# A change to a kernel

A Trainium2 kernel in raw Bass. Each change is traced through the code before it is run; then its result is given, and at the end why.

## The inputs

The reference program's inputs, by name, type and shape:

~~~text
x: float32 [1, 128, 256]
ctx_1024: float32 [1, 12544, 256]
mask_BxSxS2_bf0: bool [1, 128, 12544]
L0_xattn_Wq: float32 [256, 256]
L0_xattn_bq: float32 [256]
L0_xattn_Wk: float32 [256, 256]
L0_xattn_bk: float32 [256]
L0_xattn_Wv: float32 [256, 256]
L0_xattn_bv: float32 [256]
L0_attn_Wqvk: float32 [256, 768]
L0_attn_Wo: float32 [256, 256]
L0_ffn_w_gate: float32 [768, 256]
L0_ffn_w_up: float32 [768, 256]
L0_ffn_w_down: float32 [256, 768]
~~~

## The kernel

This version passes the check below. Parts that the changes do not touch are left out, as marked.

~~~python
import concourse.bass as bass
from concourse import mybir
from contextlib import ExitStack
H = 16
HD = 16
D = H * HD
Q = 128
SK = 12544
F = 768
P = 128
DC = D // P
KT = SK // P
T = 7
NB = KT // T
BK = T * P
HK = BK // 2
HT = H // DC
PR = H // 2
SLOTS = 3
STRIDE = SLOTS + 1
SR = 96
VW = HD + 1
TILE_ROWS = P // 4
PAIR_ROWS = P // 2
MAX_ROWS = (32, 96)
NG = H // 2
PIECES = 4
UP = (4, 4, 6)
NU = len(UP)
ORDER = [(t, a) for m in range(DC) for t in range(T) for a in range(m * PR // DC, (m + 1) * PR // DC)]
GROUPS = [ORDER[g + sum(UP[:w]):g + sum(UP[:w + 1])] for g in range(0, T * PR, sum(UP)) for w in range(NU)]
UNITS = len(GROUPS)
HU = UNITS // DC
SLOTS_P = 2 * NU
WHOLE = 2
RAW = PR // 2
V_TILES = [range(t, min(t + 2, T)) for t in range(0, T, 2)]
NV = len(V_TILES)
PROJECTIONS = (("k", 0, 0), None, ("v", 0), None, ("k", 0, 1), None, ("v", 1), None,
               ("k", 1, 0), None, ("v", 2), None, ("k", 1, 1), None, ("v", 3), None)
ROOT_GUESS = 1597463007.0
LEAST = -3.0e38
MAGIC = 12582912.0
TILE_PARTS = (slice(0, 1), slice(1, 3), slice(3, 6))
EPS = 1e-5
BIG = -float(2 ** 60)
BLOCK = 32
FT = F // P
FH = F // 2
LAG = NG // 2
PREPARE_SLOT = 9
WARM_FIRST = 9
WARM_OPEN = 2
WARM_FOLD = 23
WARM_PASS = 5
WARM_SELF = (0, 0, 0, 1)
WARM = (14, 10, 7, 8, 9, 13, 6, 2)
def perceiver_layer(nc: bass.Bass, x_d, ctx_d, maskn_d, maskt_d, wqn_d, wqr_d, bqn_d, bqr_d, wk_d, bk_d, wv_d, bv_d,
                    wqvk_d, wo_d, wgate_d, wup_d, wdown_d, eye_d, headmask_d, pairmask_d, causal_d, out_d):
    f32, f32r, bf16 = mybir.dt.float32, mybir.dt.float32r, mybir.dt.bfloat16
    i32, u8 = mybir.dt.int32, mybir.dt.uint8
    ALU, ACT, AX = mybir.AluOpType, mybir.ActivationFunctionType, mybir.AxisListType
    k_hi_d = nc.dram_tensor("k_hi_scratch", [NB, DC, P, BK], f32, kind="Internal").ap()
    k_lo_d = nc.dram_tensor("k_lo_scratch", [NB, DC, P, BK], f32, kind="Internal").ap()
    v_d = nc.dram_tensor("v_scratch", [NB, P, T * H * VW], f32, kind="Internal").ap()
    with ExitStack() as stack_of_contexts:
        enter = stack_of_contexts.enter_context
        def sb(name, shape, dt=f32):
            return enter(nc.sbuf_tensor(name, shape, dt))
        def sem(name):
            return enter(nc.semaphore(name))
        early = sb("early", [P, 2 * DC * BK + 3 * BK + 2 * T * H * VW])
        ctx_t = early[:, 0:DC * BK]
        staged = early[:, DC * BK:DC * BK + BK].bitcast(bf16).rearrange("p (b h k) -> p b h k", b=2, h=2)
        running_at, o2 = DC * BK + BK, DC * BK + BK + H * HK // 2
        running = early[:, running_at:o2].bitcast(bf16).rearrange("p (h k) -> p h k", h=H)
        v_new = early[:, o2:o2 + 2 * T * H * VW].rearrange("p (b t h w) -> p b t h w", b=2, t=T, h=H)
        WN = 3 * DC * F
        w_raw = early[:, 0:WN]
        late = early[:, WN:WN + 4096]
        ctx_bufs = (ctx_t, sb("ctx_b", [P, DC * BK])[:, :])
# ... lines 82 to 136 left out
        ps_a = enter(nc.psum_tensor("ps_a", [P, 7, 512], f32))
        ps_k = enter(nc.psum_tensor("ps_k", [P, 512], f32))
        ps_v = ps_a[:, 6, :]
        UNIT_BANK = [sum(UP[:n]) // 2 for n in range(NU)]
        attended = ps_k[:, :]
        ps_x = ps_a[:, 4, :]
        flipped_banks = (ps_a[:, 4, :], ps_a[:, 5, :], ps_v, ps_k[:, :])
        wk_in, wv_in, w_high, eyes_set = sem("wk_in"), sem("wv_in"), sem("w_high"), sem("eyes_set")
        x_in, eye_in, wqn_in, bq_in, masks_in, rows_in = (
# ... lines 146 to 153 left out
        hi_stored = [[sem(f"hi_stored{i}{m}") for m in range(DC)] for i in range(2)]
        lo_stored = [sem(f"lo_stored{m}") for m in range(DC)]
        v_stored = [sem(f"v_stored{i}") for i in range(2)]
        stack_in = [[sem(f"stack_in{i}{m}") for m in range(DC)] for i in range(2)]
# ... lines 158 to 164 left out
        k_projected, v_projected, v_evacuated = (sem(n) for n in ("k_projected", "v_projected", "v_evacuated"))
        hi_ready, lo_ready = sem("hi_ready"), sem("lo_ready")
        rounded, stack_split = sem("rounded"), sem("stack_split")
        max_scored, max_taken = sem("max_scored"), sem("max_taken")
# ... lines 169 to 210 left out
        def first_piece(tile, n):
            c, half = n % 2, slice(n // 2 * HK, (n // 2 + 1) * HK)
            return tile[:, c, half]
        def group_heads(u):
            m, e, n = u // 4, u // 2 % 2, u % 2
            rows = ((2, 3), (0, 1)) if n == 0 else ((0, 1), (2, 3))
            return [[(j, m * HT + 2 * j + e) for j in part] for part in rows]
        def copied_rows(u):
            return running[:, 2 * (u ^ 1):2 * (u ^ 1) + 2, :]
        def pair_scores(u, w):
            bank = w * (2 + 2 * (u % 2))
            return ps_a[:, bank:bank + 2, 0:HK]
        def cell(u, k, ab):
            if UP[u % NU] == 4:
                return ab, k
            if ab == 0:
                return (1, k) if k < 2 else (0, k - 2)
            return (2, k) if k < 4 else (1, k - 2)
        def max_rows(ab, part):
            row, a = MAX_ROWS[ab], part * PR // 2
            return (q_stack[row:row + 1, a:a + PR // 2, ab, :],
                    ps_a[row:row + 1, 3 + 2 * part:5 + 2 * part, :].rearrange("p n (a b q) -> p (n a) b q", a=2, b=2)[:, :, ab, :])
        def split_first(s, m):
            return m == 0 or isinstance(s, int) and s < WHOLE
        def low_keys_done(s, m, n):
            if isinstance(s, int) and s < WHOLE:
                return (s * DC + m) * 2 + n + 1
            return s * 2 + WHOLE * 2 + n + 1
        def scored_in(slot):
            u = slot // 2
            return (1, u + LAG) if u < LAG else (0, u - LAG)
        block = enter(nc.Block())
        @block.sync
        def _(sp):
            sp.dma_start(x0[:], x_d).then_inc(x_in, 16)
            sp.dma_start(eye[:], eye_d).then_inc(eye_in, 16)
            sp.dma_start(w_kv[:, 0:DC * D], wk_d.rearrange("p c n -> p (c n)")).then_inc(wk_in, 16)
            for n in range(2):
                half = slice(n * HK, (n + 1) * HK)
                sp.dma_start(ctx_t.rearrange("p (c k) -> p c k", c=DC)[:, :, half], ctx_d[0][:, :, half]).then_inc(first_in[n], 16)
            sp.dma_start(w_kv[:, DC * D:], wv_d.rearrange("p c n -> p (c n)")).then_inc(wv_in, 16)
            sp.dma_start(wqn[:], wqn_d).then_inc(wqn_in, 16)
            sp.dma_start(bk[:], bk_d).then_inc(bk_in, 16)
            sp.dma_start(bqn[:], bqn_d).then_inc(bq_in, 16)
            sp.dma_start(head_mask[:], headmask_d).then_inc(masks_in, 16)
            for n in range(2):
                blocks = slice(n * NB // 2, (n + 1) * NB // 2)
                sp.dma_start(mask_all.rearrange("p (b k) -> p b k", b=NB)[:, blocks, :],
                             maskn_d[blocks].rearrange("b p k -> p b k")).then_inc(mask_all_in[n], 16)
            sp.dma_start(causal[:], causal_d).then_inc(causal_in, 16)
            sp.wait_ge(row_mask_clear, 1)
            for slot in range(1, STRIDE):
                sp.dma_start(row_mask[slot::STRIDE, 0:2], pairmask_d[0:2 * HD, :]).then_inc(rows_in, 16)
            sp.dma_start(row_mask[SLOTS::STRIDE, 2:4], pairmask_d[0:2 * HD, :]).then_inc(rows_in, 16)
            sp.dma_start(ctx_bufs[1], ctx_d[1]).then_inc(ctx_in[1], 16)
            sp.dma_start(bv[:], bv_d).then_inc(bv_in, 16)
            sp.dma_start(wqvk[:], wqvk_d).then_inc(attn_w_in, 16)
            sp.dma_start(wo[:], wo_d).then_inc(attn_w_in, 16)
            def load(s, par):
                sp.wait_ge(ctx_split, (s - 1) * PIECES)
                sp.dma_start(ctx_bufs[par], ctx_d[s]).then_inc(ctx_in[par], 16)
            def store_keys(s, par, m):
                sp.wait_ge(hi_ready, (s * DC + m + 1) * 2)
                sp.dma_start(k_hi_d[s, m], k_hi[:, par, m, :].bitcast(f32)).then_inc(hi_stored[par][m], 16)
                if split_first(s, m):
                    sp.wait_ge(lo_ready, low_keys_done(s, m, 1))
                    sp.dma_start(k_lo_d[s, m], k_lo[:, m, :].bitcast(f32)).then_inc(lo_stored[m], 16)
            def store_values(s, par):
                sp.wait_ge(v_evacuated, s * NV + NV)
                sp.dma_start(v_d[s], v_new[:, par].rearrange("p t h w -> p (t h w)")).then_inc(v_stored[par], 16)
            def move(s, par):
                load(s + 2, par)
                store_keys(s, par, 0)
                store_keys(s, par, 1)
                store_values(s, par)
            for s in range(WHOLE):
                move(s, s)
            with sp.Fori(2, NB // 2) as i:
                for par in range(2):
                    move(i * 2 - 2 + par, par)
            def load_keys(b, par, m):
                for slot in range(1, STRIDE):
                    src = (k_lo_d if slot == 2 and split_first(b, m) else k_hi_d)[b, m]
                    sp.dma_start(k_stack[slot::STRIDE, par, m * PR // 2:(m + 1) * PR // 2, :].bitcast(f32),
                                 src.rearrange("(p r) k -> r p k", r=2 * HD)).then_inc(stack_in[par][m], 16)
            def load_values(b, par):
                sp.dma_start(v_in[:, par * T * H * VW:(par + 1) * T * H * VW], v_d[b]).then_inc(v_back[par], 16)
            def wait_keys_stored(b):
                for m in range(DC):
                    sp.wait_ge(hi_stored[b][m], 16)
                    sp.wait_ge(lo_stored[m], 16 * (b + 1))
            wait_keys_stored(0)
            for m in range(DC):
                load_keys(0, 0, m)
            for par in range(2):
                for m in range(DC):
                    store_keys(NB - 2 + par, par, m)
                store_values(NB - 2 + par, par)
            sp.wait_ge(w_split, 2)
            sp.wait_ge(q_spread, 8)
            sp.wait_ge(v_stored[0], 16)
            load_values(0, 0)
            wait_keys_stored(1)
            sp.wait_ge(consts_set, 9)
            for m in range(DC):
                load_keys(1, 1, m)
            sp.wait_ge(v_stored[1], 16)
            load_values(1, 1)
            for m in range(DC):
                for par in range(2):
                    sp.wait_ge(hi_stored[par][m], 16 * NB // 2)
                sp.wait_ge(lo_stored[m], 16 * (WHOLE if m else NB))
            for par in range(2):
                sp.wait_ge(v_stored[par], 16 * NB // 2)
            sp.wait_ge(hi_ready, NB * DC * 2)
            sp.wait_ge(row_max_ready, NB + 1)
            sp.dma_start(w_raw[:, 0:DC * F], wup_d).then_inc(ffn_w_in, 16)
            sp.dma_start(w_raw[:, DC * F:2 * DC * F], wgate_d).then_inc(ffn_w_in, 16)
            sp.dma_start(w_raw[:, 2 * DC * F:], wdown_d).then_inc(ffn_w_in, 16)
            with sp.Fori(1, NB // 2) as i:
                for par in range(2):
                    b = i * 2 + par
                    for m in range(DC):
                        sp.wait_ge(scored, (b - 2) * UNITS + (m + 1) * HU)
                        load_keys(b, par, m)
                    sp.wait_ge(prob_slots_free, (b - 1) * UNITS + SLOTS_P)
                    load_values(b, par)
            sp.wait_ge(out_stored, 16)
        @block.gpsimd
        def _(pool):
            fills = ((zeros_b[:], 0.0),
                     (v_new.rearrange("p b t h w -> p (b t h) w")[:, :, HD:VW], 1.0),
                     (ones_c[:], 1.0), (magic[:, 0:1], MAGIC), (magic[:, 1:2], -MAGIC), (magic[:, 2:3], EPS),
                     (k_stack[:, 0, 0:PR // 2, :].bitcast(f32), 1.0),
                     (k_stack[:, 0, PR // 2:, :].bitcast(f32), 1.0))
            for n, (fill, value) in enumerate(fills[:-2]):
                nc.gpsimd.memset(fill, value).then_inc(consts_set, 1)
                pool.wait_ge(consts_set, n + 1)
            def split_context(s, par, first):
                for n in range(PIECES):
                    pool.wait_ge(ctx_hi_ready, s * PIECES + n + 1)
                    if not first:
                        pool.wait_ge(run_taken, (s - 2) * NG + LAG + 2 * n)
                    c, half = n // 2, slice(n % 2 * HK, (n % 2 + 1) * HK)
                    nc.gpsimd.tensor_tensor(ctx_lo[:, par, c, half], ctx_bufs[par][:, c * BK:(c + 1) * BK][:, half],
                                            ctx_hi[:, par, c, half].bitcast(f32), ALU.subtract).then_inc(ctx_split, 1)
            def load_rows(s, par, first):
                if not first:
                    pool.wait_ge(mask_in[par], (s - par) * 8)
                    pool.wait_ge(max_scored, (s - 1) * NG)
                pool.dma_start(mask_b[:, par, :], maskn_d[s].bitcast(u8)).then_inc(mask_in[par], 16)
            def spread_queries(ab):
                nc.gpsimd.tensor_scalar(q_stack[:, :, ab, :], qr, row_mask[:, ab:ab + 1], 1.0, ALU.mult,
                                        ALU.mult).then_inc(q_spread, 1)
                nc.gpsimd.tensor_scalar(qh, qr, row_mask[:, 2 + ab:3 + ab], 1.0, ALU.mult, ALU.mult).then_inc(q_spread, 1)
                pool.wait_ge(q_spread, 4 * ab + 1)
                nc.gpsimd.tensor_scalar(q_stack[:, :, ab, :], q_stack[:, :, ab, :].bitcast(f32), row_mask[:, 4:5], 1.0,
                                        ALU.mult, ALU.mult).then_inc(q_spread, 1)
                pool.wait_ge(q_spread, 4 * ab + 3)
                nc.gpsimd.tensor_tensor(q_stack[:, :, ab, :], q_stack[:, :, ab, :].bitcast(f32), qh,
                                        ALU.add).then_inc(q_spread, 1)
                pool.wait_ge(q_spread, 4 * ab + 4)
# ... lines 373 to 392 left out
                load_rows(i * 2 + 1, 1, False)
            pool.wait_ge(v_projected, NB * NV)
            pool.wait_ge(ctx_split, NB * PIECES)
            nc.gpsimd.memset(k_stack[:, 1, :, :].bitcast(f32), 1.0).then_inc(consts_set, 1)
            pool.wait_ge(max_scored, NB * NG)
            for b in range(2):
                pool.wait_ge(mask_in[b], NB * 8)
                pool.dma_start(mask_b[:, b, :], maskt_d[b].bitcast(u8)).then_inc(mask_t_in[b], 16)
            with pool.Fori(1, NB // 2) as i:
                for par in range(2):
                    b = i * 2 + par
                    pool.wait_ge(mask_t_in[par], i * 16)
                    pool.wait_ge(scored, (b - 1) * UNITS)
                    pool.dma_start(mask_b[:, par, :], maskt_d[b].bitcast(u8)).then_inc(mask_t_in[par], 16)
        @block.scalar
        def _(act):
            def high_piece(s, par, n):
                c, half = n // 2, slice(n % 2 * HK, (n % 2 + 1) * HK)
                act.wait_ge(ctx_in[par], s * 8 + par * 8)
                nc.scalar.copy(ctx_hi[:, par, c, half], ctx_bufs[par][:, c * BK:(c + 1) * BK][:, half]).then_inc(ctx_hi_ready, 1)
            def root(nth):
                act.wait_ge(variance_ready, nth)
                nc.scalar.activation(small[:, 2:3], stats[:, 9:10], ACT.Sqrt, bias=magic[:, 2:3]).then_inc(root_ready, 1)
            def high_weights(part, arrived):
                act.wait_ge(arrived, 16)
                nc.scalar.copy(w_hi[:, part].rearrange("p c n -> p (c n)"),
                               w_kv[:, part * DC * D:(part + 1) * DC * D]).then_inc(w_high, 1)
            act.wait_ge(consts_set, 6)
            nc.scalar.activation(stats[:, 20:21], magic[:, 0:1], ACT.Sqrt)
            act.wait_ge(eye_in, 16)
            nc.scalar.copy(eye_4.rearrange("p (n s) -> p n s", s=STRIDE),
                           eye[:, :].unsqueeze(2).to_broadcast([P, P, STRIDE])).then_inc(eye_spread, 1)
            root(1)
            nc.scalar.activation(stats[:, 21:22], magic[:, 1:2], ACT.Exp)
            high_weights(0, wk_in)
            for n in range(PIECES):
                act.wait_ge(first_in[n // 2], 16)
                nc.scalar.copy(first_piece(ctx_hi[:, 0], n), first_piece(ctx_bufs[0].rearrange("p (c k) -> p c k", c=DC), n)
                               ).then_inc(ctx_hi_ready, 1)
            high_weights(1, wv_in)
            act.wait_ge(bk_in, 16)
            def evacuate_keys(s, par, m, n, first):
                act.wait_ge(k_projected, (s * DC + m) * 2 + n + 1)
                if not first and n == 0:
                    act.wait_ge(hi_stored[par][m], (s - par) * 8)
                keys = k_hi[:, par, m, n * HK:(n + 1) * HK]
                nc.scalar.activation(keys if first or m == 0 else keys.bitcast(f32), ps_k[:, 0:HK], ACT.Identity,
                                     bias=bk[:, m:m + 1]).then_inc(hi_ready, 1)
            def evacuate_values(s, par, k):
                act.wait_ge(v_projected, s * NV + k + 1)
                tiles = V_TILES[k]
                nc.scalar.copy(v_new[:, par, tiles[0]:tiles[-1] + 1, :, 0:HD],
                               ps_v[:, 0:len(tiles) * D].rearrange("p (t h d) -> p t h d", t=len(tiles), h=H)
                               ).then_inc(v_evacuated, 1)
            def copy_scores(s, u):
                act.wait_ge(max_scored, s * NG + u + 1)
                if isinstance(s, int) and s == 0:
                    nc.scalar.copy(copied_rows(u), pair_scores(u, 0)).then_inc(run_taken, 1)
                else:
                    act.wait_ge(run_taken, s * NG + u - 1)
                    nc.scalar.copy(staged[:, u % 2], pair_scores(u, 0)).then_inc(max_copied, 1)
            def evacuate(s, par, first=False, ahead=2):
                if not (isinstance(s, int) and s < 2):
                    act.wait_ge(max_scored, (s - 1) * NG)
                    act.wait_ge(v_stored[par], (s - par) * 8)
                for slot, work in enumerate(PROJECTIONS):
                    if first and slot == PREPARE_SLOT:
                        act.wait_ge(causal_in, 16)
                        nc.scalar.copy(causal_b[:], causal[:]).then_inc(eyes_set, 1)
                    if slot % 2:
                        continue
                    if work[0] == "v":
                        evacuate_values(s, par, work[1])
                        if first and work[1] == 0:
                            nc.scalar.mul(big_eye[:], eye[:], BIG).then_inc(eyes_set, 1)
                            nc.scalar.copy(eye_b[:], eye[:]).then_inc(eyes_set, 1)
                        if first and work[1] == 1:
                            high_piece(1, 1, 0)
                            high_piece(1, 1, 1)
                            act.wait_ge(q_projected, 2)
                            nc.scalar.copy(qr.rearrange("p a q -> p (a q)"),
                                           ps_a[:, 4:6, :].rearrange("p a n -> p (a n)")).then_inc(q_copied, 1)
                            high_piece(1, 1, 2)
                            high_piece(1, 1, 3)
                    else:
                        evacuate_keys(s, par, work[1], work[2], isinstance(s, int) and s < 2)
                        if first and slot == 0:
                            act.wait_ge(bq_in, 16)
                            nc.scalar.mul(bqs[:], bqn[:], HD ** -0.5).then_inc(bias_ready, 1)
                            act.wait_ge(bias_ready, 1)
                            act.wait_ge(q_projected, 1)
                            for m in range(DC):
                                nc.scalar.activation(x3[:, m * Q:(m + 1) * Q], ps_a[:, 1, m * Q:(m + 1) * Q], ACT.Identity,
                                                     bias=bqs[:, m:m + 1], scale=HD ** -0.5).then_inc(x3_ready, 1)
                    of_last, u = scored_in(slot)
                    if not (of_last and first):
                        copy_scores(s - of_last, u)
                    if not first and ahead > 0 and slot in (2, 6, 10):
                        if slot == 2:
                            act.wait_ge(v_projected, s * NV)
                        high_piece(s + 1, 1 - par, slot // 4 + 1)
                    if ahead > 1 and slot == 14:
                        act.wait_ge(v_projected, s * NV + 3)
                        high_piece(s + 2, par, 0)
            evacuate(0, 0, first=True)
            evacuate(1, 1)
            with act.Fori(1, NB // 2 - 1) as i:
# ... lines 500 to 534 left out
            act.wait_ge(transposed, 3)
            nc.scalar.copy(xt[:, :, :].rearrange("p c q -> p (c q)"), ps_k[:, 0:D]).then_inc(transposed_copied, 1)
            act.wait_ge(gate_scale_ready, 1)
            nc.scalar.activation(gate_q[:, FH:F], ps_a[:, 3, 0:FH], ACT.Identity, bias=magic[:, 0:1],
                                 scale=small[:, 9:10]).then_inc(gate_shifted, 1)
            act.wait_ge(gate_ready, 1)
# ... lines 541 to 543 left out
            act.wait_ge(up_scale_ready, 1)
            nc.scalar.activation(up_q.rearrange("p (n f) -> p n f", n=2), ps_a[:, 0:2, 0:FH], ACT.Identity,
                                 bias=magic[:, 0:1], scale=small[:, 13:14]).then_inc(up_shifted, 1)
            act.wait_ge(up_clipped, 1)
            nc.scalar.activation(up_q, up_q, ACT.Identity, bias=magic[:, 1:2]).then_inc(up_unshifted, 1)
            act.wait_ge(up_unshifted, 1)
            act.wait_ge(both_scales_ready, 1)
# ... lines 551 to 553 left out
            for part in TILE_PARTS[1:]:
                columns = hidden[:, part.start * Q:part.stop * Q]
                nc.scalar.activation(columns, columns, ACT.Identity, bias=magic[:, 0:1],
                                     scale=small[:, 9:10]).then_inc(part_shifted, 1)
            act.wait_ge(result_ready, 1)
            act.dma_start(out_d, x3[:]).then_inc(out_stored, 16)
        @block.vector
        def _(dve):
            steps = [0]
            def link(instruction):
                steps[0] += 1
                instruction.then_inc(dve_steps, 1)
                dve.wait_ge(dve_steps, steps[0])
            def layernorm_by_root(nth, src):
                link(nc.vector.bn_stats(stats[:, 0:6], src))
                nc.vector.bn_aggr(stats[:, 8:10], stats[:, 0:6]).then_inc(variance_ready, 1)
                dve.wait_ge(variance_ready, nth)
                nc.vector.tensor_scalar(small[:, 1:2], stats[:, 9:10], EPS, -0.5, ALU.add, ALU.mult)
                dve.wait_ge(root_ready, nth)
                link(nc.vector.reciprocal(small[:, 3:4], small[:, 2:3]))
                link(nc.vector.tensor_scalar(small[:, 6:7], small[:, 3:4], small[:, 3:4], small[:, 1:2], ALU.mult, ALU.mult))
                link(nc.vector.tensor_scalar(small[:, 5:6], small[:, 6:7], 1.5, small[:, 3:4], ALU.add, ALU.mult))
                return nc.vector.tensor_scalar(xn[:], src, stats[:, 8:9], small[:, 5:6], ALU.subtract, ALU.mult)
            def copy_turned(nth, psum):
                dve.wait_ge(transposed, nth)
                nc.vector.tensor_copy(xt[:, :, :].rearrange("p c q -> p (c q)"), psum).then_inc(transposed_copied, 1)
# ... lines 580 to 583 left out
            def low_piece(n):
                dve.wait_ge(ctx_hi_ready, n + 1)
                nc.vector.tensor_tensor(first_piece(ctx_lo[:, 0], n), first_piece(ctx_bufs[0].rearrange("p (c k) -> p c k", c=DC), n),
                                        first_piece(ctx_hi[:, 0], n).bitcast(f32), ALU.subtract).then_inc(ctx_split, 1)
            def low_weights(part):
                dve.wait_ge(w_high, part + 1)
                nc.vector.tensor_tensor(w_lo[:, part].rearrange("p c n -> p (c n)"), w_kv[:, part * DC * D:(part + 1) * DC * D],
                                        w_hi[:, part].rearrange("p c n -> p (c n)").bitcast(f32),
                                        ALU.subtract).then_inc(w_split, 1)
# ... lines 593 to 597 left out
            def low_keys(s, par, m, n):
                half = slice(n * HK, (n + 1) * HK)
                dve.wait_ge(hi_ready, (s * DC + m) * 2 + n + 1)
                if n == 0 and not (isinstance(s, int) and s == 0):
                    dve.wait_ge(lo_stored[m], s * 16)
                nc.vector.scalar_tensor_tensor(k_lo[:, m, half], ps_k[:, 0:HK], bk[:, m:m + 1],
                                               k_hi[:, par, m, half].bitcast(f32), ALU.add,
                                               ALU.subtract).then_inc(lo_ready, 1)
            low_keys(0, 0, 0, 0)
            low_piece(2)
# ... lines 608 to 615 left out
            def ask_flag(n):
                dve.wait_ge(mask_all_in[n], 16)
                nc.vector.tensor_reduce(flag_f[:, n:n + 1], mask_all[:, n * SK // 8:(n + 1) * SK // 8], AX.X,
                                        ALU.max).then_inc(flag_asked, 1)
# ... lines 620 to 628 left out
            def maximum(s, par, u):
                known = isinstance(s, int)
                dve.wait_ge(max_scored, s * NG + u + 1)
                nc.vector.tensor_reduce(block_max[:, 2 * u:2 * u + 2, par], pair_scores(u, 1), AX.X, ALU.max).then_inc(max_taken, 1)
                if not (known and s == 0):
                    if u % LAG == 0:
                        dve.wait_ge(run_taken, (s - 1) * NG + LAG + u)
                    dve.wait_ge(max_copied, (s - 1) * NG + u + 1)
                    nc.vector.tensor_tensor(copied_rows(u), copied_rows(u), staged[:, u % 2], ALU.max).then_inc(run_taken, 1)
            def fold_block_maxima(s, par):
                dve.wait_ge(max_taken, s * NG + NG)
                dve.wait_ge(row_max_ready, s + 1)
                nc.vector.tensor_tensor(row_max, row_max, block_max[:, :, par], ALU.max).then_inc(row_max_ready, 1)
            def step(s, par, slots=range(0, H, 2)):
                for slot in slots:
                    work = PROJECTIONS[slot]
                    if work[0] == "k" and split_first(s, work[1]):
                        low_keys(s, par, work[1], work[2])
                    of_last, u = scored_in(slot)
                    maximum(s - of_last, (1 - par) if of_last else par, u)
                    if u == NG - 1:
                        fold_block_maxima(s - 1, 1 - par)
# ... lines 651 to 653 left out
                step(i * 2, 0)
                step(i * 2 + 1, 1)
            for u in range(LAG, NG):
                maximum(NB - 1, 1, u)
            dve.wait_ge(run_taken, NB * NG)
            dve.wait_ge(max_taken, NB * NG)
            dve.wait_ge(row_max_ready, NB)
            width = HK // 2
            while width >= HK // 16:
                link(nc.vector.tensor_tensor(running[:, :, 0:width], running[:, :, 0:width], running[:, :, width:2 * width],
                                             ALU.max))
                width //= 2
            link(nc.vector.tensor_reduce(run_max, running[:, :, 0:2 * width], AX.X, ALU.max))
            nc.vector.tensor_reduce(neg_max[:], block_max[:, :, :], AX.X, ALU.max,
                                    negate=True).then_inc(row_max_ready, 1)
            dve.wait_ge(q_spread, 8)
            for part in range(2):
                dve.wait_ge(max_rows_ready, 2 * part + 2)
                nc.vector.tensor_scalar(*max_rows(1, part), 1.0, None, ALU.mult).then_inc(second_rows_set, 1)
            link(nc.vector.tensor_reduce(slot_is[:], eye[:, :].rearrange("p (r s) -> p s r", s=STRIDE), AX.X, ALU.add))
            link(nc.vector.tensor_scalar(hi_sign[:], slot_is[:, 2:3], -2.0, 1.0, ALU.mult, ALU.add))
            link(nc.vector.tensor_tensor(hi_sign[:], hi_sign[:], slot_is[:, 0:1], ALU.subtract))
            for par in range(2):
                dve.wait_ge(v_stored[par], 16 * NB // 2)
            def arrived(b):
                dve.wait_ge(stack_in[b % 2][1], b // 2 * 48 + 48)
            def round_row(b, n):
                done = (b - WHOLE) * RAW + n
                if done >= len(signed):
                    dve.wait_ge(stack_split, WHOLE * RAW + done - len(signed) + 1)
                nc.vector.tensor_scalar(signed[done % len(signed)], k_stack[:, b % 2, PR - RAW + n, :].bitcast(f32),
                                        hi_sign[:], slot_is[:, 0:1], ALU.mult, ALU.add).then_inc(rounded, 1)
            def split_stack(b):
                arrived(b)
                round_row(b, 0)
                for n in range(RAW):
                    if n + 1 < RAW:
                        round_row(b, n + 1)
                    done = (b - WHOLE) * RAW + n
                    dve.wait_ge(rounded, done + 1)
                    row = k_stack[:, b % 2, PR - RAW + n, :]
                    nc.vector.scalar_tensor_tensor(row, row.bitcast(f32), slot_is[:, 2:3], signed[done % len(signed)].bitcast(f32),
                                                   ALU.mult, ALU.add).then_inc(stack_split, 1)
            for b in range(WHOLE):
                arrived(b)
                nc.vector.memset(peak[:, b:b + 1], 0.0).then_inc(stack_split, RAW)
            dve.wait_ge(ffn_w_in, 48)
            scale_b = w_scale[:, :].unsqueeze(2).to_broadcast([P, WN // BLOCK, BLOCK])
            rec_b = w_rec[:, :].unsqueeze(2).to_broadcast([P, WN // BLOCK, BLOCK])
            link(nc.vector.tensor_reduce(w_scale[:], w_blocks, AX.X, ALU.max, apply_absolute_value=True))
            link(nc.vector.tensor_scalar(w_scale[:], w_scale[:], 1.0 / 7.0, 1e-12, ALU.mult, ALU.max))
            link(nc.vector.reciprocal(w_rec[:], w_scale[:]))
            link(nc.vector.tensor_tensor(w_blocks, w_blocks, rec_b, ALU.mult))
            split_stack(2)
            link(nc.vector.tensor_scalar(w_raw, w_raw, MAGIC, MAGIC, ALU.add, ALU.subtract))
            link(nc.vector.tensor_scalar(w_raw, w_raw, 7.0, -8.0, ALU.min, ALU.max))
            split_stack(3)
            link(nc.vector.tensor_tensor(w_blocks, w_blocks, scale_b, ALU.mult))
            split_stack(4)
            link(nc.vector.transpose(down_w[:], w_raw[:, 2 * DC * F:]))
            link(nc.vector.transpose(w_raw[:, 2 * DC * F:], w_raw[:, DC * F:2 * DC * F]))
            nc.vector.transpose(w_raw[:, DC * F:2 * DC * F], w_raw[:, 0:DC * F]).then_inc(weights_ready, 1)
            for b in range(5, NB):
                split_stack(b)
            dve.wait_ge(bv_in, 16)
            link(nc.vector.tensor_tensor(x1[:], x0[:], bv[:], ALU.add))
            dve.wait_ge(prob_slots_free, NB * UNITS + SLOTS_P)
            for half in range(2):
                nc.vector.tensor_copy(sums_sb[:, half * D:(half + 1) * D], attended[:, half * D:(half + 1) * D]
                                      ).then_inc(sums_copied, 1)
            dve.wait_ge(sums_turned, 1)
            turned = ps_x.rearrange("p (h r) -> p h r", r=32)
            link(nc.vector.reciprocal(stats[:, 0:H], turned[:, :, HD]))
            link(nc.vector.tensor_tensor(xn[:, :].rearrange("p (h d) -> p h d", h=H), turned[:, :, 0:HD],
                                         stats[:, 0:H].unsqueeze(2).to_broadcast([P, H, HD]), ALU.mult))
            link(nc.vector.tensor_tensor(x1[:], x1[:], xn[:], ALU.add))
            layernorm_by_root(2, x1[:]).then_inc(normed, 1)
            copy_turned(2, ps_k[:, 0:D])
            nc.vector.memset(v2_sb[:, :, HD:VW], 1.0)
            dve.wait_ge(q2_projected, 1)
            nc.vector.tensor_tensor(q2_split.rearrange("p e m q -> p e (m q)"),
                                    ps_a[:, 4, 0:D].unsqueeze(1).to_broadcast([P, 2, D]),
                                    parity_mask[:, :].unsqueeze(2).to_broadcast([P, 2, D]), ALU.mult).then_inc(q2_copied, 1)
            for j in range(4):
                dve.wait_ge(self_scored, 1)
                nc.vector.tensor_reduce(self_max[:, 4 * j:4 * j + 4], ps_a[:, j, :].rearrange("p (n k) -> p n k", n=4),
                                        AX.X, ALU.max, negate=True).then_inc(self_max_ready, 1)
            for half in range(2):
                dve.wait_ge(self_attended, half + 1)
                nc.vector.tensor_copy(sums_sb[:, half * D:(half + 1) * D], ps_a[:, half, half * D:(half + 1) * D]
                                      ).then_inc(self_copied, 1)
            dve.wait_ge(self_turned, 2)
            link(nc.vector.reciprocal(stats[:, 0:H], turned[:, :, HD]))
# ... lines 747 to 753 left out
            dve.wait_ge(wv_turned, 1)
            nc.vector.tensor_copy(xt[:, :, :].rearrange("p c q -> p (c q)"), ps_k[:, 0:D]).then_inc(wv_copied, 1)
            dve.wait_ge(wo_done, 1)
            link(nc.vector.tensor_tensor(x2[:], ps_x[:, 0:D], x1[:], ALU.add))
            def ask_peak(views):
                for n, view in enumerate(views):
                    last = nc.vector.tensor_reduce(peak[:, n:n + 1], view, AX.X, ALU.max, apply_absolute_value=True)
                last.then_inc(peak_ready, 1)
            def scales(nth, count, at):
                dve.wait_ge(peak_spread, nth)
                link(nc.vector.tensor_reduce(small[:, at:at + 1], ps_x[:, 0:count * P], AX.X, ALU.max))
                link(nc.vector.tensor_scalar(small[:, at:at + 1], small[:, at:at + 1], 1.0 / 32767.0, 1e-12,
                                             ALU.mult, ALU.max))
                return nc.vector.reciprocal(small[:, at + 1:at + 2], small[:, at:at + 1])
            def shift_up(dst, src, at):
                return nc.vector.tensor_scalar(dst, src, small[:, at + 1:at + 2], MAGIC, ALU.mult, ALU.add)
            def limit(dst):
                return nc.vector.tensor_scalar(dst, dst, MAGIC + 32767.0, MAGIC - 32768.0, ALU.min, ALU.max)
# ... lines 772 to 811 left out
            for n, part in enumerate(TILE_PARTS):
                at = slice(part.start * Q, part.stop * Q)
                columns = hidden[:, at]
                if n == 0:
                    link(shift_up(columns, columns, 8))
                else:
                    dve.wait_ge(part_shifted, n)
                if n == 0:
# ... lines 820 to 822 left out
            dve.wait_ge(down_done, 1)
            nc.vector.scalar_tensor_tensor(x3[:], ps_k[:, 0:D], small[:, 8:9], x2[:], ALU.mult, ALU.add).then_inc(result_ready, 1)
        @block.tensor
        def _(pe):
            part_pairs = ((w_hi, ctx_hi), (w_hi, ctx_lo), (w_lo, ctx_hi))
            terms = [(w, part, c) for w, part in part_pairs for c in range(DC)]
            def project_keys(s, par, m, n):
                very_first = isinstance(s, int) and s == 0 and m == 0 and n == 0
                if not very_first:
                    if n == 1:
                        last_s, last_m, last_n = s, m, 0
                    else:
                        last_s, last_m, last_n = (s, 0, 1) if m == 1 else (s - 1, 1, 1)
                    if split_first(last_s, last_m):
                        pe.wait_ge(lo_ready, low_keys_done(last_s, last_m, last_n))
                    else:
                        pe.wait_ge(hi_ready, (s * DC + m) * 2 + n)
                for k, (w, part, c) in enumerate(terms):
                    if very_first:
                        pe.wait_ge((ctx_hi_ready, ctx_split, w_split)[k // DC], c + 1 if k < 2 * DC else 1)
                    last = nc.tensor.matmul(ps_k[:, 0:HK], w[:, 0, c, m * P:(m + 1) * P],
                                            part[:, par, c, n * HK:(n + 1) * HK], start=(k == 0), stop=(k == len(terms) - 1))
                last.then_inc(k_projected, 1)
            def project_values(s, par, k):
                if not (isinstance(s, int) and s == 0 and k == 0):
                    pe.wait_ge(v_evacuated, s * NV + k)
                for n, t in enumerate(V_TILES[k]):
                    for j, (w, part, c) in enumerate(terms):
                        last = nc.tensor.matmul(ps_v[:, n * D:(n + 1) * D], part[:, par, c, t * P:(t + 1) * P],
                                                w[:, 1, c, :], start=(j == 0), stop=(j == len(terms) - 1))
                last.then_inc(v_projected, 1)
            def project(s, par, slot):
                work = PROJECTIONS[slot]
                if work is None:
                    return
                if work[0] == "k":
                    project_keys(s, par, *work[1:])
                else:
                    project_values(s, par, work[1])
            def score_for_max(s, par, u, masked):
                m, n = u // 4, u % 2
                if u % LAG == 0:
                    pe.wait_ge(hi_ready, (s * DC + m + 1) * 2)
                if isinstance(s, int) and s * NG + u == 1:
                    pe.wait_ge(q_copied, 1)
                if u == 0 and masked:
                    pe.wait_ge(mask_in[par], (s - par) * 8 + 16)
                opening = isinstance(s, int) and s * NG + u - 1 < NG
                if opening and s * NG + u > 0:
                    pe.wait_ge(run_taken, s * NG + u)
                if not opening:
                    pe.wait_ge(max_copied, (s - 1) * NG + u)
                if not (opening and s * NG + u < 2):
                    pe.wait_ge(max_taken, s * NG + u - 1)
                keys = slice(n * HK, (n + 1) * HK)
                outs = []
                for w, part in enumerate(group_heads(u)):
                    for at, (j, head) in enumerate(part):
                        rows = slice(j * TILE_ROWS, (j + 1) * TILE_ROWS)
                        outs.append(pair_scores(u, w)[:, at, :])
                        last = nc.tensor.matmul(outs[-1], q_pair[rows, head % 2, m, :], k_upper[rows, par, m, keys],
                                                start=True, stop=not masked, skip_group_check=True)
                if masked:
                    for out in outs:
                        last = nc.tensor.matmul(out, big_eye[:], mask_b[:, par, keys], start=False, stop=True,
                                                skip_group_check=True)
                last.then_inc(max_scored, 1)
            def keep_clock(bank, count):
                for _ in range(count):
                    nc.tensor.matmul(bank, zeros_b[:, 0:P], zeros_b[:], start=True, stop=True)
# ... lines 893 to 896 left out
            for c in range(DC):
                last = nc.tensor.transpose(ps_a[:, 0, c * Q:(c + 1) * Q], xn[:, c * P:(c + 1) * P], eye[:])
            last.then_inc(transposed, 1)
            keep_clock(ps_v, WARM_OPEN)
            pe.wait_ge(w_high, 1)
            project(0, 0, 0)
            pe.wait_ge(transposed_copied, 1)
            pe.wait_ge(wqn_in, 16)
            for m in range(DC):
                for c in range(DC):
                    last = nc.tensor.matmul(ps_a[:, 1, m * Q:(m + 1) * Q], wqn[:, c, m * P:(m + 1) * P], xt[:, c, :],
                                            start=(c == 0), stop=(c == DC - 1))
            last.then_inc(q_projected, 1)
            pe.wait_ge(w_split, 2)
            project(0, 0, 2)
            pe.wait_ge(ctx_split, PIECES)
            project(0, 0, 4)
            project(0, 0, 6)
            pe.wait_ge(x3_ready, DC)
            pe.wait_ge(eye_spread, 1)
            for a in range(PR):
                last = nc.tensor.matmul(ps_a[:, 4 + a // 4, (a % 4) * Q:(a % 4 + 1) * Q],
                                        eye_4[:, (a % 4) * P:(a % 4 + 1) * P],
                                        x3[:, (a // 4) * Q:(a // 4 + 1) * Q], start=True, stop=True)
            last.then_inc(q_projected, 1)
            pe.wait_ge(flag_asked, 2)
            for n in range(2):
                last = nc.tensor.matmul(ps_a[0:1, 3, 0:1], flag_f[:, n:n + 1], ones_c[:], start=(n == 0), stop=(n == 1))
            last.then_inc(flag_summed, 1)
            project(0, 0, 8)
            pe.wait_ge(flag_ready, 1)
            masked_flag = pe.value_load(flag_i[0:1, 0:1], min_val=0, max_val=1)
            def attend(masked):
                pe.wait_ge(q_ready, 1)
                pe.wait_ge(eyes_set, 2)
                def slots(s, par, which):
                    for slot in which:
                        project(s, par, slot)
                        of_last, u = scored_in(slot)
                        score_for_max(s - of_last, (1 - par) if of_last else par, u, masked)
                def step(s, par):
                    pe.wait_ge(ctx_split, (s + 1) * PIECES)
                    slots(s, par, range(0, H, 2))
                score_for_max(0, 0, 0, masked)
                slots(0, 0, range(H - 2 * LAG + 2, H, 2))
                step(1, 1)
                pe.wait_ge(lo_ready, WHOLE * DC * 2)
                with pe.Fori(1, NB // 2) as i:
                    step(i * 2, 0)
                    step(i * 2 + 1, 1)
                for u in range(LAG, NG):
                    score_for_max(NB - 1, 1, u, masked)
                pe.wait_ge(hi_ready, NB * DC * 2)
                keep_clock(attended, WARM_FOLD)
                pe.wait_ge(row_max_ready, NB + 1)
                pe.wait_ge(v_evacuated, NB * NV)
                columns = [head for u in range(NG) for _, head in group_heads(u)[1]]
                for h in range(H):
                    last = nc.tensor.matmul(ps_a[MAX_ROWS[h % 2]:MAX_ROWS[h % 2] + 1, 3 + h // 4, (h % 4) * Q:(h % 4 + 1) * Q], neg_max[:, columns.index(h):columns.index(h) + 1], eye_b[:],
                                            start=True, stop=True)
                    if h % 4 == 3:
                        last.then_inc(max_rows_ready, 1)
                nc.tensor.matmul(attended, zeros_b[:, 0:P], zeros_b[:], start=True, stop=True,
                                 skip_group_check=True).then_inc(prob_slots_free, SLOTS_P)
                pe.wait_ge(q_spread, 8)
                pe.wait_ge(consts_set, 8)
                def score(b_par, u, shared):
                    base = UNIT_BANK[u % NU]
                    if masked:
                        places = [(cell(u, k, ab), t) for k, (t, _) in enumerate(GROUPS[u]) for ab in range(2)]
                        for (bank, at), t in places:
                            nc.tensor.matmul(ps_a[:, base + bank, at * Q:(at + 1) * Q], big_eye[:],
                                             mask_b[:, b_par, t * P:(t + 1) * P], start=(at == 0), stop=False,
                                             skip_group_check=True)
                    for k, (t, a) in enumerate(GROUPS[u]):
                        for ab in range(2):
                            bank, at = cell(u, k, ab)
                            if UP[u % NU] == 6 and (k, ab) == (4, 1):
                                pe.wait_ge(shared_scored, shared)
                            half = slice(ab * PAIR_ROWS, (ab + 1) * PAIR_ROWS)
                            last = nc.tensor.matmul(ps_a[:, base + bank, at * Q:(at + 1) * Q],
                                                    k_stack[half, b_par, a, t * P:(t + 1) * P], q_stack[half, a, ab, :],
                                                    start=not masked, stop=True, skip_group_check=True)
                            if UP[u % NU] == 6 and (k, ab) == (1, 0):
                                last.then_inc(shared_scored, 1)
                    last.then_inc(scored, 1)
                def add_up(b_par, u, slot):
                    for k in range(2 * len(GROUPS[u])):
                        t, a = GROUPS[u][k // 2]
                        h = 2 * a + k % 2
                        j, c = h % 4, h // 4
                        bank, at = cell(u, k // 2, k % 2)
                        col = bank * 4 + at
                        last = nc.tensor.matmul(attended[32 * j:32 * j + VW, c * Q:(c + 1) * Q], v_ring[:, b_par, t, h, :],
                                                probs[slot][:, col * Q:(col + 1) * Q], start=False, stop=False,
                                                skip_group_check=True)
                    last.then_inc(prob_slots_free, 1)
                def arrive(b, par, m):
                    if m == 0:
                        pe.wait_ge(stack_in[par][m], (b - par) * 24 + 48)
                    else:
                        pe.wait_ge(stack_split, (b + 1) * RAW)
                    if masked and m == 0:
                        pe.wait_ge(mask_t_in[par], (b - par) * 8 + 16)
# ... lines 1001 to 1034 left out
            def finish():
# ... lines 1036 to 1039 left out
                def turn_rows(nth):
                    pe.wait_ge(normed, nth)
                    for c in range(DC):
                        last = nc.tensor.transpose(ps_k[:, c * Q:(c + 1) * Q], xn[:, c * P:(c + 1) * P], eye[:])
                    last.then_inc(transposed, 1)
                for j in range(4):
# ... lines 1046 to 1051 left out
                def project_rows(out, at):
                    for c in range(DC):
                        last = nc.tensor.matmul(out, wqvk[:, c, at:at + P], xt[:, c, :], start=(c == 0), stop=(c == DC - 1))
                    return last
# ... lines 1056 to 1064 left out
                def self_scores(banks, flipped):
                    for m in range(DC):
                        for e in range(2):
                            for j in range(4):
                                rows = slice(j * TILE_ROWS, (j + 1) * TILE_ROWS)
                                q, keys = q2_split[rows, e, m, :], k2_t[rows, m, :]
                                n = 2 * m + e
                                last = nc.tensor.matmul(banks[j][:, n * Q:(n + 1) * Q], keys if flipped else q, q if flipped else keys,
                                                        start=False, stop=not flipped, skip_group_check=True)
                    return last
                def causal_terms(js):
                    for j in js:
                        nc.tensor.matmul(flipped_banks[j], causal_b[:], big_eye[:].unsqueeze(1).to_broadcast([P, 4, Q]),
                                         start=True, stop=False, skip_group_check=True)
# ... lines 1079 to 1085 left out
                def lower(j):
                    pe.wait_ge(self_max_ready, j + 1)
                    for n in range(4):
                        at = 4 * j + n
                        last = nc.tensor.matmul(flipped_banks[j][:, n * Q:(n + 1) * Q], self_max[:, at:at + 1].to_broadcast([P, P]),
                                                eye_b[:], start=False, stop=True, skip_group_check=True)
                    last.then_inc(self_lowered, 1)
                def attend_self(j):
                    pe.wait_ge(self_exp, j + 1)
                    for n in range(4):
                        h = n // 2 * HT + 2 * j + n % 2
                        last = nc.tensor.matmul(ps_a[32 * n:32 * n + VW, j // 2, j * Q:(j + 1) * Q], v2_sb[:, h, :], s_probs_t[:, j, n, :],
                                                start=True, stop=True, skip_group_check=True)
                    return last
# ... lines 1100 to 1113 left out
                for c in range(DC):
                    last = nc.tensor.transpose(ps_k[:, c * Q:(c + 1) * Q], xn[:, c * P:(c + 1) * P], eye[:])
                last.then_inc(wv_turned, 1)
                pe.wait_ge(wv_copied, 1)
# ... lines 1118 to 1120 left out
                def spread_peaks(nth, count):
                    pe.wait_ge(peak_ready, nth)
                    for n in range(count):
                        last = nc.tensor.matmul(ps_x[:, n * P:(n + 1) * P], peak[:, n:n + 1].to_broadcast([P, P]), eye[:],
                                                start=True, stop=True)
                    last.then_inc(peak_spread, 1)
# ... lines 1127 to 1149 left out
                for n, part in enumerate(TILE_PARTS):
                    pe.wait_ge(part_ready, n + 1)
                    for t in range(part.start, part.stop):
                        last = nc.tensor.matmul(ps_k[:, 0:D], hidden[:, t * Q:(t + 1) * Q], down_wt[:, t, :], start=(t == 0), stop=(t == FT - 1))
                last.then_inc(down_done, 1)
            for masked in (False, True):
# ... lines 1156 to 1158 left out
def kernel(x, ctx_1024, mask_BxSxS2_bf0, L0_xattn_Wq, L0_xattn_bq, L0_xattn_Wk, L0_xattn_bk, L0_xattn_Wv, L0_xattn_bv,
# ... lines 1160 to 1163 left out
    def chunks(w):
        return np.ascontiguousarray(np.asarray(w).reshape(-1, P, np.asarray(w).shape[1]).transpose(1, 0, 2))
    def squares(w):
        n_out, n_in = np.asarray(w).shape
        w = np.asarray(w).reshape(n_out // 32, 32, n_in // P, P // 32, 32)
        return w.transpose(3, 1, 2, 0, 4).reshape(P, n_in // P * n_out)
    def words(a):
        return np.ascontiguousarray(a).view(np.int32)
# ... lines 1172 to 1199 left out
    for name, a in arrays.items():
        a = np.ascontiguousarray(a)
        inputs[f"in_{name}"] = a
        args.append(nc.dram_tensor(f"in_{name}", a.shape, mybir.dt.from_np(a.dtype), kind="ExternalInput").ap())
    out = nc.dram_tensor("out", (Q, D), mybir.dt.float32, kind="ExternalOutput").ap()
# ... lines 1205 to 1208 left out
~~~

## The check

Each version is built for the chip and then run in the instruction-level simulator with its race detector on. The run must end, and the outputs must be finite and agree with the reference within bounds. A version can fail by a data race, a semaphore race, a deadlock, NaN or inf, wrong values, a read of memory that it has not written, or a refusal by the build. The simulator fills memory that was never written with NaN and refuses most reads of bytes that still belong to an earlier tile.

## Change 1, to the kernel above

~~~diff
--- before.py
+++ after.py
@@ -32,7 +32,7 @@
 UNITS = len(GROUPS)
 HU = UNITS // DC
 SLOTS_P = 2 * NU
-WHOLE = 2
+WHOLE = 1
 RAW = PR // 2
 V_TILES = [range(t, min(t + 2, T)) for t in range(0, T, 2)]
 NV = len(V_TILES)
@@ -283,7 +283,7 @@
                 store_keys(s, par, 0)
                 store_keys(s, par, 1)
                 store_values(s, par)
-            for s in range(WHOLE):
+            for s in range(2):
                 move(s, s)
             with sp.Fori(2, NB // 2) as i:
                 for par in range(2):
@@ -298,7 +298,8 @@
             def wait_keys_stored(b):
                 for m in range(DC):
                     sp.wait_ge(hi_stored[b][m], 16)
-                    sp.wait_ge(lo_stored[m], 16 * (b + 1))
+                    if split_first(b, m):
+                        sp.wait_ge(lo_stored[m], 16 * (b + 1))
             wait_keys_stored(0)
             for m in range(DC):
                 load_keys(0, 0, m)
@@ -436,7 +437,7 @@
                 if not first and n == 0:
                     act.wait_ge(hi_stored[par][m], (s - par) * 8)
                 keys = k_hi[:, par, m, n * HK:(n + 1) * HK]
-                nc.scalar.activation(keys if first or m == 0 else keys.bitcast(f32), ps_k[:, 0:HK], ACT.Identity,
+                nc.scalar.activation(keys if split_first(s, m) else keys.bitcast(f32), ps_k[:, 0:HK], ACT.Identity,
                                      bias=bk[:, m:m + 1]).then_inc(hi_ready, 1)
             def evacuate_values(s, par, k):
                 act.wait_ge(v_projected, s * NV + k + 1)
@@ -940,7 +941,7 @@
                 score_for_max(0, 0, 0, masked)
                 slots(0, 0, range(H - 2 * LAG + 2, H, 2))
                 step(1, 1)
-                pe.wait_ge(lo_ready, WHOLE * DC * 2)
+                pe.wait_ge(lo_ready, low_keys_done(1, 0, 1))
                 with pe.Fori(1, NB // 2) as i:
                     step(i * 2, 0)
                     step(i * 2 + 1, 1)
~~~

### Trace

1. The diff, hunk by hunk.
   - `WHOLE` goes from 2 to 1. It feeds `split_first`, `low_keys_done`, the final `lo_stored` waits, `round_row`, `split_stack` and the vector loop `for b in range(WHOLE)`.
   - The sync `move` prologue becomes `range(2)`, touching `ctx_in`, `hi_stored`, `lo_stored`, `v_stored`.
   - `wait_keys_stored` waits on `lo_stored[m]` only when `split_first(b, m)`.
   - `evacuate_keys` picks the output type of `k_hi` by `split_first(s, m)`.
   - The tensor wait before the loop becomes `low_keys_done(1, 0, 1)` on `lo_ready`.

2. Constants: NB = 14, DC = 2, PR = 8, RAW = 4. The only block and half whose treatment changes is s=1, m=1, where `split_first(1, 1)` turns false.

3. Do the `lo_ready` counts still agree? Vector issues `low_keys` for s=0 on both m (values 1 to 4), then two per block for m=0. For s=1, `low_keys_done` gives 2+2+n+1 = 5, 6. For s=2 it gives 7, 8, and for s=13 it gives 29, 30. The total of increments is 4 + 13*2 = 30. The new tensor wait is for 6, exactly what block 1 supplies. The old 8 would also be met only by block 2. Counts agree.

4. Is `ps_k` still protected in block 1? For (1,1,1) the previous unit is (1,1,0), not split first, so `pe.wait_ge(hi_ready, (s * DC + m) * 2 + n)` waits for 7, the increment of that evacuation. For (1,1,0) the previous is (1,0,1), `lo_ready` 6. Vector no longer reads `ps_k` for (1,1). For (2,0,0) the wait is `hi_ready` 8, the last evacuation of block 1. Closed.

5. Stores and loads. `move(1, 1)` skips the low store for m=1, so `lo_stored[1]` ends at 16; the final wait asks `16 * (WHOLE if m else NB)` = 16. `wait_keys_stored(1)` asks `lo_stored[0]` for 32 and skips m=1. `load_keys(1, 1, 1)` takes slot 2 from `k_hi_d`, whose data is now the full fp32 key, written through `keys.bitcast(f32)`. The prologue `range(2)` keeps `load(2)`, `load(3)` and both stores. This side is consistent.

6. Block 1, m=1 is therefore raw in `k_stack[:, 1, 4:8, :]`, and vector must split it. Who does? The printed lines are `for b in range(WHOLE)`, now b=0 only, adding RAW = 4 to `stack_split`; then `split_stack(2)`, `split_stack(3)`, `split_stack(4)` and `range(5, NB)`. No `split_stack(1)` stands between them, and this stretch of the vector block is printed whole.

7. Does vector reach `split_stack(2)`? It first needs `ffn_w_in` 48, from sync after `row_max_ready` NB+1, which vector itself gave earlier. Then `arrived(2)` asks `stack_in[0][1]` for 96, which needs `load_keys(2, 0, 1)` after `scored` reaches UNITS. Block 0's m=1 part needs `stack_split` (0+1)*4 = 4, which is met. Part of the attend schedule is left out; if block 0 did not finish, vector would already stand at `arrived(2)`.

8. Run `split_stack(2)` with WHOLE = 1. `round_row(2, 0)` has done = (2-1)*4+0 = 4. If `len(signed)` is at most 4 it waits `stack_split` for 4+4-len+1, at least 5, while the count is 4, and nothing later in vector's queue can run. The length of `signed` is in left-out lines. If it is larger, `round_row(2, 0)` and `round_row(2, 1)` run, `rounded` becomes 2, and `dve.wait_ge(rounded, done + 1)` asks for 5. The printed incrementer of `rounded` is `round_row`, further down this same vector stream. Both lengths stop vector.

9. In the old code done began at 0 with `stack_split` at 8, so the first `rounded` wait was 1 with 2 increments given. The formulas assume that the first block split is b = WHOLE, which no longer holds.

10. Tensor side: `arrive(1, 1, 1)` waits `stack_split` for (1+1)*4 = 8. Only 4 arrive, because b=1 contributes nothing and vector stops in `split_stack(2)` before its first increment (step 8). So the attention of block 1 also stops, and tensor never issues the scores from the raw rows; wrong values from them cannot come first.

11. Could another fault come earlier? The new type selection for symbolic s gives f32r for m=0 and f32 for m=1, the same as before; only (1,1) is new, and its store uses `.bitcast(f32)` anyway. The ScalarE output keeps the same bytes and shape. No new unordered access was found in steps 3 to 5.

12. Weighing: the projection and store phase is consistent, but the split of block 1 is missing, and vector waits for counts that only its own later instructions could give, on every schedule. Tensor starves on `stack_split` 8, sync then never sees `out_stored`. The forecast is a hang.

Verdict before the run: it deadlocks (chance of passing: 3 in 100).

### Result

The version deadlocked.

~~~text
DeadlockException: Deadlock detected!
simulate(): machine quiescent with 31 timeline(s) still parked — deadlock:
  core 0 I-1102: parked on SemWait { wait: SyncWait { sync_type: semaphore, id: 165, ant_name: Some("scored"), wait_mode: sem_ge_reg, wait_value: None, wait_reg: Some("Activation_tmp_1099") }, receive_overhead_ns: 4 }
  core 0 I-1503: parked on SemWait { wait: SyncWait { sync_type: semaphore, id: 158, ant_name: Some("stack_split"), wait_mode: sem_ge_imm, wait_value: Some(6), wait_reg: None }, receive_overhead_ns: 7 }
  core 0 I-3010: parked on SemWait { wait: SyncWait { sync_type: semaphore, id: 158, ant_name: Some("stack_split"), wait_mode: sem_ge_reg, wait_value: None, wait_reg: Some("PE_tmp_3007") }, receive_overhead_ns: 29 }
[cut]
~~~

## Trying a fix

Steps 6 to 8 found it. I-1503's immediate 6 is `WHOLE * RAW + done - len(signed) + 1` with `done` 4, so `len(signed)` is likely 3. I-3010 fits `arrive` on `stack_split`; I-1102 waits on `scored`. The message is cut. Block 1 needs `split_stack(1)`.

~~~diff
--- before.py
+++ after.py
@@ -706,4 +706,5 @@
             link(nc.vector.reciprocal(w_rec[:], w_scale[:]))
             link(nc.vector.tensor_tensor(w_blocks, w_blocks, rec_b, ALU.mult))
+            split_stack(1)
             split_stack(2)
             link(nc.vector.tensor_scalar(w_raw, w_raw, MAGIC, MAGIC, ALU.add, ALU.subtract))
~~~

Block 1 now gives `done` 0 to 3 and raises `stack_split` from 4 to 8, so both the wait for 6 and `arrive(1, 1, 1)` are met. `arrived(1)` needs only loads that precede the weights. The call stands where `signed` was first used before, after `ffn_w_in`, which limits the risk of aliased bytes. A left-out line that still assumes the old `WHOLE` remains possible, but the printed counts agree. Chance of passing: 88 in 100.

The patched version passed the check.

The run confirms that the missing split was the whole hang, and no second fault showed; the patched version was not run on a chip. The patch cures the fault and keeps all of the change. It gives up an overlap: Tensor's `arrive(1, 1, 1)` now also waits for the weights and the first four linked weight steps. That `signed` might share bytes was a guess at left-out lines, which the run neither needed nor settled.

## Why change 1 failed

The rule comes from the code: each block must give RAW to `stack_split` before `arrive` accepts its m=1 rows, and `done` counts from block `WHOLE`, so every block from `WHOLE` on needs a `split_stack`. Before the change the two memsets covered blocks 0 and 1, and the splits began at block 2. A chip would hang too, since the printed code has no other incrementer that could meet the wait.

The trace in hindsight. The forecast was right. Steps 6 and 8 decided it, and step 10 gave the Tensor side.

Step 8 has a false branch: "If it is larger, `round_row(2, 0)` and `round_row(2, 1)` run". At length 5, `round_row(2, 1)` has done = 5 and waits for 4+5-5+1 = 5 against a count of 4, so it stops there. Both run only from length 6.

The message settles two doubts. The left-out length of `signed` in step 8 is 3. The left-out part of the attend schedule in step 7 let Vector pass `arrived(2)`.

The counts of steps 3 to 5 recount correctly, and the patched version keeps those lines and passes.

To carry over. When a constant that marks how many leading blocks skip a stage is lowered, list each block on the page and check that exactly one branch handles it. Then recompute the first semaphore wait of the stage whose index starts at that constant.
